# A change to a kernel

A Trainium2 kernel in raw Bass. Each change is traced through the code before it is run; then its result is given, and at the end why.

## The inputs

From the reference program:

~~~python
kernel_name = 'mk_conv_seq_d4_conv_nhwc256_r2_e030a0'
~~~

The reference program's inputs, by name, type and shape:

~~~text
x: float32 [4, 64, 128, 128]
L0_conv_w1: float32 [16, 64]
L0_conv_bn1_gamma: float32 [16]
L0_conv_bn1_beta: float32 [16]
L0_conv_bn1_mean: float32 [16]
L0_conv_bn1_var: float32 [16]
L0_conv_x_min: float32 [16, 4]
L0_conv_x_max: float32 [16, 4]
L0_conv_y_min: float32 [16, 4]
L0_conv_y_max: float32 [16, 4]
L0_conv_bn2_gamma: float32 [64]
L0_conv_bn2_beta: float32 [64]
L0_conv_bn2_mean: float32 [64]
L0_conv_bn2_var: float32 [64]
L1_conv_ln1_w: float32 [4, 64]
L1_conv_ln1_b: float32 [4, 64]
L1_conv_ln2_w: float32 [4, 64]
L1_conv_ln2_b: float32 [4, 64]
L1_conv_w1: float32 [4, 2, 64, 64]
L1_conv_w2: float32 [4, 2, 64, 64]
L1_conv_b1: float32 [4, 2, 64]
L1_conv_b2: float32 [4, 2, 64]
L1_conv_mlp_w1: float32 [4, 64, 256]
L1_conv_mlp_b1: float32 [4, 256]
L1_conv_mlp_w2: float32 [4, 256, 64]
L1_conv_mlp_b2: float32 [4, 64]
L2_conv_w1: float32 [16, 64]
L2_conv_bn1_gamma: float32 [16]
L2_conv_bn1_beta: float32 [16]
L2_conv_bn1_mean: float32 [16]
L2_conv_bn1_var: float32 [16]
L2_conv_x_min: float32 [16, 4]
L2_conv_x_max: float32 [16, 4]
L2_conv_y_min: float32 [16, 4]
L2_conv_y_max: float32 [16, 4]
L2_conv_bn2_gamma: float32 [64]
L2_conv_bn2_beta: float32 [64]
L2_conv_bn2_mean: float32 [64]
L2_conv_bn2_var: float32 [64]
L3_conv_w1: float32 [16, 64]
L3_conv_bn1_gamma: float32 [16]
L3_conv_bn1_beta: float32 [16]
L3_conv_bn1_mean: float32 [16]
L3_conv_bn1_var: float32 [16]
L3_conv_x_min: float32 [16, 4]
L3_conv_x_max: float32 [16, 4]
L3_conv_y_min: float32 [16, 4]
L3_conv_y_max: float32 [16, 4]
L3_conv_bn2_gamma: float32 [64]
L3_conv_bn2_beta: float32 [64]
L3_conv_bn2_mean: float32 [64]
L3_conv_bn2_var: float32 [64]
~~~

## The kernel

This version passes the check below. Parts that the changes do not touch are left out, as marked.

~~~python
from contextlib import ExitStack
import numpy as np
import concourse.bass as bass
from concourse import mybir
F32 = mybir.dt.float32
F16 = mybir.dt.float16
I32 = mybir.dt.int32
ALU = mybir.AluOpType
ACT = mybir.ActivationFunctionType
AX = mybir.AxisListType
P = 128
B, C = 4, 64
# ... lines 13 to 57 left out
def chain(eng, sem, count, ins):
    count[0] += 1
    ins.then_inc(sem, 1)
    eng.wait_ge(sem, count[0])
# ... lines 62 to 69 left out
def box_layer(nc, layer, const, w, turns, src, dst, zd, s_par, s_z_out):
    tag = f"box{layer}"
    par_before, z_before = layer * 16 * N_PAR, layer * 16 * UNITS // 4
    with ExitStack() as ctx:
        def sb(name, shape):
            return ctx.enter_context(nc.sbuf_tensor(f"{tag}_{name}", shape, F32))
# ... lines 76 to 105 left out
        s_step, s_sqrt, s_var = (sem(x) for x in ("step", "sqrt", "var"))
# ... lines 107 to 133 left out
        with nc.Block() as block:
# ... lines 135 to 178 left out
            def _(pool):
# ... lines 180 to 192 left out
                def make_raw(i, u):
                    if not is_first_group(i):
                        pool.wait_ge(s_taps, i * 3 + u - 2)
                    for axis in range(2):
                        e = edges[:, axis, :, bass.ds((i * 3 + u) * NB, NB)]
                        d = delta[:, axis, None, None, :].broadcast_to([P, 2, NB, P])
                        ins = nc.gpsimd.tensor_tensor(raw[:, u, 2 * axis:2 * axis + 2], d,
                                                      e[:, :, :, None].broadcast_to([P, 2, NB, P]), ALU.add)
# ... lines 201 to 216 left out
            def _(dve):
                n = [0]
                V = nc.vector
                def make_taps(i, u, part):
# ... lines 221 to 225 left out
                    elif part == 1:
# ... lines 227 to 234 left out
                V.tensor_scalar(inv1[:], bn1r[:, 1, :], BN1_EPS, None, ALU.add).then_inc(s_var1, 1)
                dve.wait_ge(s_sqrt1, 1)
                chain(dve, s_step, n, V.reciprocal(inv1[:], inv1[:]))
                chain(dve, s_step, n, V.tensor_tensor(inv1[:], inv1[:], bn1r[:, 0, :], ALU.mult))
# ... lines 239 to 242 left out
                V.tensor_scalar(inv1c[:], bn1c[:, 0:1], BN1_EPS, None, ALU.add).then_inc(s_var, 1)
                dve.wait_ge(s_sqrt, 1)
                chain(dve, s_step, n, V.reciprocal(inv1c[:], inv1c[:]))
                chain(dve, s_step, n, V.tensor_tensor(inv1c[:], inv1c[:], bn1c[:, 1:2], ALU.mult))
                chain(dve, s_step, n, V.tensor_tensor(bias1[:, 0:1], inv1c[:], bn1c[:, 2:3], ALU.mult))
                V.tensor_tensor(bias1[:, 1:2], bn1c[:, 3:4], bias1[:, 0:1], ALU.subtract).then_inc(s_bias1, 1)
                def second_bn():
                    dve.wait_ge(s_par, par_before + 16 * N_PAR)
                    V.tensor_scalar(t2[:, 0, :], bn2[:, 3, :], BN2_EPS, None, ALU.add).then_inc(s_var, 1)
                    dve.wait_ge(s_sqrt, 2)
                    chain(dve, s_step, n, V.reciprocal(t2[:, 0, :], t2[:, 0, :]))
                    chain(dve, s_step, n, V.tensor_tensor(t2[:, 0, :], t2[:, 0, :], bn2[:, 0, :], ALU.mult))
                    V.tensor_tensor(bias2, t2[:, 0, :], bn2[:, 2, :], ALU.mult)
                    V.tensor_tensor(t2[:, 1, :], edges[:, 0, 0, :], edges[:, 0, 1, :], ALU.subtract)
                    chain(dve, s_step, n, V.tensor_tensor(t2[:, 2, :], edges[:, 1, 0, :], edges[:, 1, 1, :],
                                                          ALU.subtract))
                    V.tensor_tensor(bias2, bn2[:, 1, :], bias2, ALU.subtract)
                    chain(dve, s_step, n, V.tensor_tensor(t2[:, 1, :], t2[:, 1, :], t2[:, 2, :], ALU.mult))
                    chain(dve, s_step, n, V.reciprocal(t2[:, 2, :], t2[:, 1, :]))
# ... lines 262 to 264 left out
                for t in range(0, UNITS, 2):
# ... lines 266 to 268 left out
                    V.tensor_scalar(zs[:, t % 4, :], banks[z_banks[t % 4]][:], bias1[:, 1:2], None, ALU.add
# ... lines 270 to 280 left out
                def group(i):
                    for l in range(steps(i)):
# ... lines 283 to 288 left out
                        V.tensor_tensor(summed[:, l % 2], pre[:, l % 2], res, ALU.add).then_inc(s_sum, 1)
# ... lines 290 to 294 left out
            def _(act):
# ... lines 296 to 334 left out
                def group(i):
                    for l in range(steps(i)):
# ... lines 337 to 344 left out
                        elif not is_first_group(i):
# ... lines 346 to 349 left out
            def _(pe):
# ... lines 351 to 359 left out
                def first(i, l):
# ... lines 361 to 363 left out
                    elif b == 0:
# ... lines 365 to 396 left out
        clear(nc, [s_par1, s_par_c, s_var1, s_sqrt1, s_w1, s_bias1, s_step, s_sqrt, s_var, s_z_mm, s_z_dve, s_z_act]
# ... lines 398 to 400 left out
def box_rows(nc, layer, const, w, src, dst, zd, s_par, s_z_out):
# ... lines 402 to 404 left out
    with ExitStack() as ctx:
        def sb(name, shape):
            return ctx.enter_context(nc.sbuf_tensor(f"{tag}_{name}", shape, F32))
# ... lines 408 to 435 left out
        s_step, s_sqrt, s_var = (sem(n) for n in ("step", "sqrt", "var"))
# ... lines 437 to 445 left out
        with nc.Block() as block:
# ... lines 447 to 473 left out
            def _(pool):
# ... lines 475 to 487 left out
                def make_raw(k):
                    if k >= 2:
                        pool.wait_ge(s_taps, k - 1)
                    for axis in range(2):
                        e = edges[:, axis, :, k * NB:(k + 1) * NB]
                        d = delta[:, axis, None, None, :].broadcast_to([P, 2, NB, P])
                        ins = nc.gpsimd.tensor_tensor(raw[:, k % 2, 2 * axis:2 * axis + 2], d,
                                                      e[:, :, :, None].broadcast_to([P, 2, NB, P]), ALU.add)
# ... lines 496 to 506 left out
            def _(dve):
# ... lines 508 to 522 left out
                V.tensor_scalar(inv1[:], bn1r[:, 1, :], BN1_EPS, None, ALU.add).then_inc(s_var1, 1)
                dve.wait_ge(s_sqrt1, 1)
                chain(dve, s_step, n, V.reciprocal(inv1[:], inv1[:]))
                chain(dve, s_step, n, V.tensor_tensor(inv1[:], inv1[:], bn1r[:, 0, :], ALU.mult))
# ... lines 527 to 530 left out
                V.tensor_scalar(inv1c[:], bn1c[:, 0:1], BN1_EPS, None, ALU.add).then_inc(s_var, 1)
                dve.wait_ge(s_sqrt, 1)
                chain(dve, s_step, n, V.reciprocal(inv1c[:], inv1c[:]))
                chain(dve, s_step, n, V.tensor_tensor(inv1c[:], inv1c[:], bn1c[:, 1:2], ALU.mult))
                chain(dve, s_step, n, V.tensor_tensor(bias1[:, 0:1], inv1c[:], bn1c[:, 2:3], ALU.mult))
                V.tensor_tensor(bias1[:, 1:2], bn1c[:, 3:4], bias1[:, 0:1], ALU.subtract).then_inc(s_bias1, 1)
                def second_bn():
                    dve.wait_ge(s_par, par_before + 16 * N_PAR)
                    V.tensor_scalar(t2[:, 0, :], bn2[:, 3, :], BN2_EPS, None, ALU.add).then_inc(s_var, 1)
                    dve.wait_ge(s_sqrt, 2)
                    chain(dve, s_step, n, V.reciprocal(t2[:, 0, :], t2[:, 0, :]))
                    chain(dve, s_step, n, V.tensor_tensor(t2[:, 0, :], t2[:, 0, :], bn2[:, 0, :], ALU.mult))
                    V.tensor_tensor(bias2, t2[:, 0, :], bn2[:, 2, :], ALU.mult)
                    V.tensor_tensor(t2[:, 1, :], edges[:, 0, 0, :], edges[:, 0, 1, :], ALU.subtract)
                    chain(dve, s_step, n, V.tensor_tensor(t2[:, 2, :], edges[:, 1, 0, :], edges[:, 1, 1, :],
                                                          ALU.subtract))
                    V.tensor_tensor(bias2, bn2[:, 1, :], bias2, ALU.subtract)
                    chain(dve, s_step, n, V.tensor_tensor(t2[:, 1, :], t2[:, 1, :], t2[:, 2, :], ALU.mult))
                    chain(dve, s_step, n, V.reciprocal(t2[:, 2, :], t2[:, 1, :]))
                    V.tensor_tensor(scale2, t2[:, 0, :], t2[:, 2, :], ALU.mult).then_inc(s_bn2, 1)
                def z_out(t):
# ... lines 552 to 554 left out
                    V.tensor_scalar(zs[:, t % 4], banks[z_banks[t % 2]][:], bias1[:, 1:2], None, ALU.add
# ... lines 556 to 574 left out
                for s in range(STEPS):
# ... lines 576 to 578 left out
                    V.tensor_tensor(summed[:, s % 2], pre[:, s % 2], res, ALU.add).then_inc(s_sum, 1)
# ... lines 580 to 677 left out
                    for j in range(NB):
                        mm = nc.tensor.matmul(banks[2 + s % 3][:, j * P:(j + 1) * P], taps[:, k % 3, 1, j, :],
                                              half1[:, s % 2, j, :], start=True, stop=True)
                    mm.then_inc(s_f2, 1)
                first(0)
                for s in range(STEPS):
                    if s + 1 < STEPS:
                        first(s + 1)
                    second(s)
        clear(nc, [s_par1, s_par_c, s_var1, s_sqrt1, s_w1, s_bias1, s_step, s_sqrt, s_var, s_turn, s_rows_dve, s_rows_act,
                   s_z_mm, s_z_dve, s_z_act] + s_image + s_z_ld
                  + [s_raw, s_clip, s_taps, s_bn2, s_f1, s_h1, s_f2, s_pre, s_sum, s_relu] + s_out)
        nc.all_engine_barrier()
GROUPS_K = (K + 2) // 3
GROUP_STEPS = 3 * B
N_PAR = 4 + 4 + 3
N_CHUNK = 17
GROUPS = C // 4
HB = 8
BLOCKS = P // HB
SH = 2 * HB
LOADS = 4
# ... lines 700 to 706 stand in the diff
ROOT_STEPS = 12
def image_of(n):
    return n // 8 * 2 + n % 2
def layer_of(n):
    return n // 2 % L
def fresh(n):
    return n < 0 or layer_of(n) == L - 1
# ... lines 714 to 722 stand in the diff
    if slot <= SPECTRUM_SLOT:
        return U_FORWARD + 4 * (slot - FORWARD_SLOT)
    if slot <= BACKWARD_SLOT:
        return min(U_SPECTRUM + slot - SPECTRUM_SLOT, U_BACKWARD)
    if slot <= NEXT_SLOTS[0]:
        return U_BACKWARD + 4 * (slot - BACKWARD_SLOT)
    return U_NEXT + sum(slot > s for s in NEXT_SLOTS)
def parts_in(q, s):
    return range(parts_before(4 * q + s), parts_before(4 * q + s + 1))
def chunk(i):
    return 1 if i == 0 else 4
def first_kw(i):
    return HALF if i == 0 else 4 * (i - 1)
def strip_row(k, u):
    return 112 - SH * k if u else SH * k
def block_row(q):
    return strip_row(q // 4, q // 2 % 2) + q % 2 * HB
def strip_pieces(k, u):
    if not u:
        return [(0, SH * k, SH)]
    return [(0, 113 - SH * k, SH)] if k else [(0, 113, SH - 1), (SH - 1, HALF, 1)]
def has_second(number):
    return 0 <= number < SETS * RUNS
def has_first(number):
    return 0 <= number < SETS * RUNS
FIRST_ROOT, END_ROOT = -7, SETS * RUNS - 1
def strips_of(r):
    if (r + 1) % SETS:
        order = ((1, 0, 3), (2, 0, 2), (1, 1, 1), (2, 1, 0))
    else:
        order = ((2, 0, 2), (1, 0, 1), (1, 1, 1), (2, 1, 0))
    return [(kind, u, lag) for kind, u, lag in order if (has_second(r + 1) if kind == 1 else has_first(r + 7))]
def strips_at(n, q):
# ... lines 756 to 761 stand in the diff
def root_step(nc, dve, step, n, view, j):
    V = nc.vector
    total, total_sq, v, r = (view(q) for q in range(4))
    if j:
        dve.wait_ge(step, n[0])
    if j == 0:
        ins = V.scalar_tensor_tensor(out=v, in0=total, scalar=-1.0 / (C * C), in1=total, op0=ALU.mult, op1=ALU.mult)
    elif j == 1:
        ins = V.scalar_tensor_tensor(out=v, in0=total_sq, scalar=1.0 / C, in1=v, op0=ALU.mult, op1=ALU.add)
    elif j == 2:
        ins = V.tensor_scalar(v, v, 0.0, LN_EPS, ALU.max, ALU.add)
    elif j == 3:
        ins = V.tensor_scalar(r.bitcast(I32), v.bitcast(I32), 1, None, ALU.logical_shift_right)
    elif j == 4:
        ins = V.tensor_scalar(r.bitcast(I32), r.bitcast(I32), -1.0, float(RSQRT_GUESS), ALU.mult, ALU.add)
    elif j in (5, 9):
        ins = V.tensor_tensor(total, r, r, ALU.mult)
    elif j == 6:
        ins = V.tensor_tensor(total, total, v, ALU.mult)
    elif j == 7:
        ins = V.scalar_tensor_tensor(out=total, in0=total, scalar=-10.0 / 3.0, in1=total, op0=ALU.add, op1=ALU.mult)
    elif j == 8:
        ins = V.scalar_tensor_tensor(out=r, in0=total, scalar=5.0, in1=r, op0=ALU.add, op1=ALU.mult)
    elif j == 10:
        ins = V.scalar_tensor_tensor(out=total, in0=total, scalar=-0.5 * CUBIC ** 3, in1=v, op0=ALU.mult, op1=ALU.mult)
    else:
        ins = V.scalar_tensor_tensor(out=r, in0=total, scalar=1.5 * CUBIC, in1=r, op0=ALU.add, op1=ALU.mult)
    n[0] += 1
    return ins.then_inc(step, 1)
def afno_layers(nc, const, w, src, dst):
    with ExitStack() as ctx:
        def sb(name, shape, dtype=F32):
            return ctx.enter_context(nc.sbuf_tensor(f"a_{name}", shape, dtype))
        def sem(name):
            s = ctx.enter_context(nc.semaphore(f"a_{name}"))
            sems.append(s)
            return s
        def psum(name, cols=BANK):
            return ctx.enter_context(nc.psum_tensor(f"a_{name}", [P, cols], F32))
        sems = []
        wide = psum("wide", 2 * BANK)
        turned, result = psum("turned"), psum("result")
        bank = [psum(f"bank{i}") for i in range(4)]
        x = sb("x", [P, P, C])
        y = [sb(f"y{i}", [P, C, P]) for i in range(2)]
        g = sb("g", [P, KW, 2, C])
        iy = g[:].rearrange("p k r c -> p (k r c)")[:, 0:C * P].rearrange("p (h c) -> p h c", c=C)
# ... lines 809 to 815 stand in the diff
        xf = sb("xf", [P, BANK])
        o1 = sb("o1", [P, BANK])
        o2 = sb("o2", [P, 3, 4, 2, C])
        mag = sb("mag", [P, 2, 4, 2, C])
        ends = sb("ends", [P, 2, 2, C])
        stat = sb("stat", [P, 4, SETS, 2, 2 * SH])
        ident, dft_w, dft_h, dft_hi, idft_e, idft_o, sym_e, sym_o = (
            sb(n, [P, P]) for n in ("ident", "dft_w", "dft_h", "dft_hi", "idft_e", "idft_o", "sym_e", "sym_o"))
        mix1_fold, mix2 = sb("mix1_fold", [P, L, P]), sb("mix2", [P, L, P])
        mix1_b, mix1_b0 = sb("mix1_b", [P, L]), sb("mix1_b0", [P, L])
        mix2_b = sb("mix2_b", [P, L, 2 * C])
        up_fold, up_b, up_b2 = sb("up_fold", [P, L, HID]), sb("up_b", [P, L, HC]), sb("up_b2", [P, L, HC])
        down, down_b = sb("down", [P, L, HC, C]), sb("down_b", [P, L])
        ln1, ln2 = sb("ln1", [P, L, 2]), sb("ln2", [P, L, 2])
        room = hidden[:].rearrange("p r j q -> p (r j q)")
        mix1, mix1_s = (room[:, i * L * P:(i + 1) * L * P].rearrange("p (l q) -> p l q", l=L) for i in range(2))
        up, up_s = (room[:, (2 + 2 * i) * L * P:(4 + 2 * i) * L * P].rearrange("p (l q) -> p l q", l=L) for i in range(2))
        centre = room[:, 6 * L * P:6 * L * P + P]
        s_const, s_wscaled, s_wfold, s_wready = (sem(n) for n in ("const", "wscaled", "wfold", "wready"))
        s_w = [sem(f"w{i}") for i in range(L)]
        s_raw = [sem(f"raw{i}") for i in range(2)]
        s_spill, s_reload = [sem(f"spill{i}") for i in range(8)], [sem(f"reload{i}") for i in range(8)]
        s_stage_out = [sem(f"stage_out{i}") for i in range(2)]
        s_stage = sem("stage")
        s_step, s_act_step = sem("step"), sem("act_step")
        s_sq, s_sq_read, s_root, s_y, s_fold = (sem(n) for n in ("sq", "sq_read", "root", "y", "fold"))
        s_zero, s_fw, s_g_dve, s_g_act = (sem(n) for n in ("zero", "fw", "g_dve", "g_act"))
        s_fh, s_xf, s_mix1, s_o1, s_mix2, s_o2 = (sem(n) for n in ("fh", "xf", "mix1", "o1", "mix2", "o2"))
        s_mag, s_top, s_masked, s_sym, s_ends = (sem(n) for n in ("mag", "top", "masked", "sym", "ends"))
        s_ih, s_iy = sem("ih"), [sem("iy_dve"), sem("iy_act")]
        s_iw, s_odd, s_even, s_x, s_x_up = (sem(n) for n in ("iw", "odd", "even", "x", "x_up"))
        s_y2, s_tr, s_yc, s_up, s_hid, s_down, s_delta, s_back, s_res = (
            sem(n) for n in ("y2", "tr", "yc", "up", "hid", "down", "delta", "back", "res"))
        def four(a):
# ... lines 850 to 855 stand in the diff
            i = fresh_count(n)
            return 16 * (SETS * i + k + 1 + (i + 1 if u else 0))
        def strip_of(n, k, u):
            row = strip_row(k, u)
            return stage[:, u] if fresh(n) else x[:, row:row + SH]
        def copy_spectrum(i, copy, negate, eng, step, count):
            ps, cs = four(bank[i % 4]), slice(4 * i, 4 * i + 4)
            re, im = ps[:, :, 0:KW].rearrange("p c k -> p k c"), ps[:, :, KW:P].rearrange("p c k -> p k c")
            copy(g[HALF:P, 1:KW - 1, 0, cs], im[HALF:P])
            chain(eng, step, count, negate(g[HALF:P, :, 1, cs], re[HALF:P]))
            copy(g[0:HALF + 1, :, 0, cs], re[0:HALF + 1])
            return copy(g[0:HALF + 1, 1:KW - 1, 1, cs], im[0:HALF + 1])
        def periods():
            for n in range(-2, RUNS + 1):
                for q in range(BLOCKS if n < RUNS else 2):
                    yield n, q
        def parts(n, q, s, inverse, forward, spectrum, backward):
            for u in parts_in(q, s):
                if u < U_FORWARD:
                    if 0 <= n < RUNS:
                        inverse(n, INVERSES // 2 + u)
                elif 0 <= n + 1 < RUNS:
                    if u < U_SPECTRUM:
                        forward(n + 1, u - U_FORWARD)
                    elif u < U_BACKWARD:
                        spectrum(n + 1, u - U_SPECTRUM)
                    elif u < U_NEXT:
                        backward(n + 1, u - U_BACKWARD)
                    else:
                        inverse(n + 1, u - U_NEXT)
        with nc.Block() as block:
            @block.sync
            def _(sp):
# ... lines 889 to 894 left out
                def spill(n, k, u):
                    row = strip_row(k, u)
                    sp.wait_ge(s_res, BLOCKS * n + 4 * k + 2 * u + 2)
# ... lines 898 to 900 left out
                def store_stage(n, k, u):
                    sp.wait_ge(s_stage, 2 * (SETS * fresh_count(n) + k) + u + 1)
                    for a, h, m in strip_pieces(k, u):
                        sp.dma_start(dst[image_of(n + 2)][:, h:h + m], stage[:, u, a:a + m]).then_inc(s_stage_out[u], 16)
                def reload(n, k, u):
                    row = strip_row(k, u)
                    if n >= 1:
                        sp.wait_ge(s_spill[2 * k + u], spilled(k, u, n - 1))
                        if not fresh(n - 1) and has_first(SETS * (n + 1) + k):
                            sp.wait_ge(s_y, 2 * (SETS * (n + 1) + k) + u + 1)
# ... lines 911 to 920 left out
                for n, q in periods():
                    if q == 0 and n >= 0 and n + 2 < RUNS and fresh(n):
                        load_raw(n)
                    if q % 4 == 3 and 0 <= n < RUNS:
                        spill(n, q // 4, 0)
                    if q % 4 == 3 and n + 2 < RUNS and fresh(n):
                        store_stage(n, q // 4, 0)
                    if q % 4 == 3:
                        m, k = (n, q // 4 - 1) if q >= 4 else (n - 1, SETS - 1)
                        if 0 <= m + 1 < RUNS:
                            for u in range(2):
                                reload(m + 1, k, u)
                    if q % 4 == 0:
                        m, k = (n, q // 4 - 1) if q else (n - 1, SETS - 1)
                        if -2 <= m and m + 2 < RUNS and fresh(m):
                            store_stage(m, k, 1)
                    if q % 4 == 1:
                        m, k = (n, q // 4 - 1) if q > 1 else (n - 1, SETS - 1)
                        if 0 <= m < RUNS:
                            spill(m, k, 1)
                for k in range(SETS):
                    for u in range(2):
                        sp.wait_ge(s_spill[2 * k + u], spilled(k, u, RUNS - 1))
            @block.gpsimd
            def _(pool):
                G = nc.gpsimd
                def inverse(n, j):
# ... lines 948 to 950 left out
                    if j == 0:
                        G.tensor_tensor(x[:, P - 1:P], x[:, P - 1:P], odd[:, HB - 1:HB], ALU.add)
                    G.tensor_tensor(x[:, lo:lo + m], x[:, lo:lo + m], odd[:, 0:m], ALU.subtract).then_inc(s_x_up, 1)
                def other(n, i):
                    pass
                def normalise(i):
                    if i % 4 == 0:
                        pool.wait_ge(s_root, i // 4 - 1 - FIRST_ROOT + 1)
                    if i >= 2:
                        pool.wait_ge(s_tr, i - 1)
                    row, r = block_row(i % BLOCKS), (i // 4 - 1) % SETS
                    r = stat[:, 3, r, 0, i % 4 * HB:(i % 4 + 1) * HB]
                    G.tensor_tensor(rows(y2[:, i % 2]), x[:, row:row + HB], r[:, :, None].broadcast_to([P, HB, C]),
                                    ALU.mult).then_inc(s_y2, 1)
                def next_y(n, k, u):
                    number = SETS * (n + 2) + k
                    pool.wait_ge(s_root, number - 7 - FIRST_ROOT + 1)
# ... lines 968 to 971 left out
                    std = stat[:, 3, (number - 7) % SETS, 1, u * SH:(u + 1) * SH][:, None, :]
                    to = upper[:] if u else y[n % 2][:, :, SH * k:SH * k + SH]
                    G.tensor_tensor(to, strip_of(n, k, u).rearrange("p h c -> p c h"), std.broadcast_to([P, C, SH]),
                                    ALU.mult).then_inc(s_y, 1)
                def fold(n, k, half):
                    number, m = SETS * (n + 2) + k, SH if k else SH - 1
                    yn, here = y[n % 2], slice(113 - SH * k, 113 - SH * k + m)
                    mirrored = slice(P - here.start, P - here.stop, -1)
                    if half == 0:
                        pool.wait_ge(s_y, 2 * number + 2)
                        if k == 0:
                            G.tensor_copy(yn[:, :, HALF:HALF + 1], upper[:, :, SH - 1:SH])
                        G.tensor_tensor(yn[:, :, here], yn[:, :, mirrored], upper[:, :, 0:m], ALU.subtract)
                    else:
                        G.tensor_tensor(yn[:, :, mirrored], yn[:, :, mirrored], upper[:, :, 0:m], ALU.add
                                        ).then_inc(s_fold, 1)
                def spectrum(n, t):
                    for j in ((t - 3,) if t < N_CHUNK + 1 else (t - 3, t - 2)):
                        if 0 <= j < N_CHUNK:
                            masked(n, j)
                def masked(n, j):
                    before, mask = N_CHUNK * n, mag[:, j % 2, :, 0]
# ... lines 994 to 1002 left out
                    ins.then_inc(s_masked, 1)
                for n, q in periods():
                    Q = BLOCKS * n + q
                    m, k = (n, q // 4 - 1) if q >= 4 else (n - 1, SETS - 1)
                    comes = -2 <= m and m + 2 < RUNS
                    for s in range(4):
                        parts(n, q, s, inverse, other, spectrum, other)
                        if s == 0 and 0 <= Q + 2 < BLOCKS * RUNS:
                            normalise(Q + 2)
# ... lines 1012 to 1018 left out
            def _(dve):
                count = [0]
# ... lines 1021 to 1028 left out
                for l in range(L):
# ... lines 1030 to 1032 left out
                    V.scalar_tensor_tensor(out=mix1_b0[:, l:l + 1], in0=bank[l][:, P + HID:P + HID + 1], scalar=float(P),
                                           in1=mix1_b[:, l:l + 1], op0=ALU.mult, op1=ALU.add)
                    V.tensor_tensor(up_b2[:, l], bank[l][:, P + HID + 1:P + HID + 1 + HC], up_b[:, l], ALU.add
                                    ).then_inc(s_wready, 1)
                def inverse(n, j):
# ... lines 1038 to 1043 left out
                    V.tensor_tensor(x[:, here], ev, x[:, here], ALU.add)
                    V.tensor_tensor(x[:, lo:lo + m], ev[:, ::-1][:, 0:m], x[:, lo:lo + m], ALU.add).then_inc(s_even, 1)
# ... lines 1046 to 1048 left out
                    V.tensor_tensor(x[:, row], od[:, 0:m][:, ::-1], x[:, row], ALU.add).then_inc(s_x, 1)
                def forward(n, i):
                    if i % 2 == 0:
# ... lines 1052 to 1058 left out
                        copy_spectrum(i, V.tensor_copy, lambda o, a: V.tensor_scalar(o, a, -1.0, None, ALU.mult),
                                      dve, s_step, count).then_inc(s_g_dve, 1)
                def spectrum(n, t):
                    m1, before = y[n % 2], N_CHUNK * n
# ... lines 1063 to 1067 left out
                    if 0 <= j < N_CHUNK:
                        k = chunk(j)
                        dve.wait_ge(s_mix2, before + j + 1)
                        if j >= 3:
                            dve.wait_ge(s_masked, before + j - 2)
                        V.tensor_tensor(o2[:, j % 3, 0:k].rearrange("p k r c -> p k (r c)"), four(bank[3])[:, 0:k],
                                        mix2_b[:, layer_of(n), None, :].broadcast_to([P, k, P]), ALU.add
# ... lines 1075 to 1079 left out
                    for j in ((t - 3,) if t < N_CHUNK + 1 else (t - 3, t - 2)):
                        if 0 <= j < N_CHUNK:
                            masks(n, j)
                def masks(n, j):
                    before = N_CHUNK * n
                    k, top = chunk(j), mag[:, j % 2, :, 0]
                    dve.wait_ge(s_mag, before + j + 1)
                    V.tensor_tensor(top[:, 0:k], top[:, 0:k], mag[:, j % 2, 0:k, 1], ALU.max).then_inc(s_top, 1)
# ... lines 1088 to 1090 left out
                    if i % 2 == 0:
                        dve.wait_ge(s_ih, GROUPS * n + i + 1)
                        V.tensor_copy(iy[:, :, 4 * i:4 * i + 4], four(bank[i % 4]).rearrange("p c h -> p h c")
                                      ).then_inc(s_iy[0], 1)
                def residual(i):
                    row = block_row(i % BLOCKS)
                    dve.wait_ge(s_back, i + 1)
                    V.tensor_tensor(x[:, row:row + HB], rows(turned), x[:, row:row + HB], ALU.add).then_inc(s_res, 1)
                def sum_up(r, kind, u):
                    if kind == 1:
                        n, k = divmod(r + 1, SETS)
                        dve.wait_ge((s_x, s_x_up)[u], INVERSES * n + 2 * k + 2)
                        row = strip_row(k, u)
                        strip = x[:, row:row + SH]
                    else:
                        n, k = divmod(r + 7, SETS)
                        n -= 2
                        if fresh(n):
                            dve.wait_ge(s_stage, 2 * (SETS * fresh_count(n) + k) + u + 1)
                        else:
                            dve.wait_ge(s_res, BLOCKS * n + 4 * k + 2 * u + 2)
                        strip = strip_of(n, k, u)
# ... lines 1113 to 1131 stand in the diff
                    if 0 <= Q - 2 < BLOCKS * RUNS:
# ... lines 1133 to 1143 stand in the diff
                count = [0]
                with nc.allow_non_contiguous_dma("small weights"):
                    act.dma_start(centre, const[CENTRE]).then_inc(s_const, 16)
                    for l in range(L):
                        loads = []
                        for t, n in ((mix1, "w1"), (mix2, "w2")):
                            for i in range(2):
                                for j in range(2):
                                    loads.append((t[i * C:(i + 1) * C, l, j * C:(j + 1) * C], w[n][l, (i + j) % 2]))
                        for t, n in ((ln1, "ln1"), (ln2, "ln2")):
                            for i in range(2):
                                loads.append((t[i * C:(i + 1) * C, l, 0:1], w[n + "_w"][l].rearrange("(c a) -> c a", a=1)))
                            loads.append((t[0:C, l, 1:2], w[n + "_b"][l].rearrange("(c a) -> c a", a=1)))
                        loads.append((mix1_b[:, l:l + 1], w["b1"][l].rearrange("r (c a) -> (r c) a", a=1)))
                        loads.append((mix2_b[:, l], w["b2"][l].rearrange("r c -> (r c)").partition_broadcast(P)))
                        for i in range(2):
                            loads.append((up[i * C:(i + 1) * C, l], w["mlp_w1"][l]))
                        loads.append((up_b[:, l], w["mlp_b1"][l].rearrange("(j p) -> p j", p=P)))
                        loads.append((down[:, l], w["mlp_w2"][l].rearrange("(j p) c -> p j c", p=P)))
                        for i in range(2):
                            loads.append((down_b[i * C:(i + 1) * C, l:l + 1], w["mlp_b2"][l].rearrange("(c a) -> c a", a=1)))
                        assert len(loads) == N_WLOAD
                        for o, i in loads:
                            act.dma_start(o, i).then_inc(s_w[l], 16)
                def inverse(n, j):
                    act.wait_ge(s_iw, INVERSES * n + j + 1)
                    act.wait_ge(s_x_up, INVERSES * n + j)
                    A(odd[:].rearrange("p h c -> p (h c)"), bank[2 * (j % 2) + 1][:], ACT.Copy).then_inc(s_odd, 1)
                def forward(n, i):
                    if i % 2 == 1:
# ... lines 1174 to 1176 left out
                        copy_spectrum(i, lambda o, a: A(o, a, ACT.Copy), lambda o, a: A(o, a, ACT.Copy, scale=-1.0),
                                      act, s_act_step, count).then_inc(s_g_act, 1)
                def spectrum(n, t):
                    before, l = N_CHUNK * n, layer_of(n)
                    j = t - 1
                    if 0 <= j < N_CHUNK:
                        cols = chunk(j) * P
                        if j == 0:
                            act.wait_ge(s_wready, l + 1)
                        act.wait_ge(s_mix1, before + j + 1)
                        if j >= 1:
                            act.wait_ge(s_mix2, before + j)
                        first = 0
                        if j == 1:
                            A(o1[:, 0:1], bank[2][:, 0:1], ACT.Relu, bias=mix1_b0[:, l:l + 1])
                            first = 1
                        A(o1[:, first:cols], bank[2][:, first:cols], ACT.Relu, bias=mix1_b[:, l:l + 1]
                          ).then_inc(s_o1, 1)
                    if t < N_CHUNK:
                        cols = chunk(t) * P
                        act.wait_ge(s_fh, before + t + 1)
                        if t >= 1:
                            act.wait_ge(s_mix1, before + t)
                        A(xf[:, 0:cols], bank[0][:, 0:cols], ACT.Copy).then_inc(s_xf, 1)
                def magnitude(n, t):
                    before, j = N_CHUNK * n, t - 2
# ... lines 1203 to 1208 stand in the diff
                def other(n, i):
                    pass
                def backward(n, i):
                    if i % 2 == 1:
                        act.wait_ge(s_ih, GROUPS * n + i + 1)
                        A(iy[:, :, 4 * i:4 * i + 4], four(bank[i % 4]).rearrange("p c h -> p h c"), ACT.Copy
                          ).then_inc(s_iy[1], 1)
                def gelu(i, j):
                    l = layer_of(i // BLOCKS)
                    act.wait_ge(s_up, HC * i + j + 1)
                    if j == 0 and i >= 2:
                        act.wait_ge(s_down, i - 1)
                    A(hidden[:, i % 2, j], wide[:], ACT.Gelu, bias=up_b2[:, l, j:j + 1]).then_inc(s_hid, 1)
                def operand(i):
                    act.wait_ge(s_tr, i + 1)
                    if i >= 2:
                        act.wait_ge(s_up, HC * (i - 1))
                    A(yc[:, i % 2], turned[:], ACT.Copy).then_inc(s_yc, 1)
                def mlp_delta(i):
                    l = layer_of(i // BLOCKS)
                    act.wait_ge(s_down, i + 1)
                    if i >= 1:
                        act.wait_ge(s_back, i)
                    A(delta[:], result[:], ACT.Identity, bias=down_b[:, l:l + 1]).then_inc(s_delta, 1)
                def square(r, kind, u):
                    if kind == 1:
                        n, k = divmod(r + 1, SETS)
                        act.wait_ge((s_x, s_x_up)[u], INVERSES * n + 2 * k + 2)
                        row = strip_row(k, u)
                        strip = x[:, row:row + SH]
                    else:
                        n, k = divmod(r + 7, SETS)
                        n -= 2
                        if fresh(n):
                            act.wait_ge(s_stage, 2 * (SETS * fresh_count(n) + k) + u + 1)
                        else:
# ... lines 1245 to 1253 stand in the diff
                        act.wait_ge(s_raw[n % 2], 16 * LOADS * (fresh_count(n) // 2 + 1))
                    if number:
                        act.wait_ge(s_y, 2 * number - 2 + u + 1)
                    if fresh_count(n) or k:
                        act.wait_ge(s_stage_out[u], staged(k - 1, u, n) if k else 16 * (SETS + u) * fresh_count(n))
                    for a, h, m in strip_pieces(k, u):
                        ins = A(stage[:, u, a:a + m], y[n % 2][:, :, h:h + m].rearrange("p c h -> p h c"), ACT.Copy)
                    ins.then_inc(s_stage, 1)
                for n, q in periods():
                    Q = BLOCKS * n + q
                    mlp = 0 <= Q < BLOCKS * RUNS
                    if 0 <= Q + 1 < BLOCKS * RUNS:
                        operand(Q + 1)
                    if mlp:
                        gelu(Q, 0)
                    if q % 4 == 3 and n + 2 < RUNS and fresh(n):
# ... lines 1270 to 1287 stand in the diff
                            fill_stage(m, k, 1)
            @block.tensor
            def _(pe):
                M = nc.tensor.matmul
                pe.wait_ge(s_const, 16 * 9)
                for l in range(L):
                    pe.wait_ge(s_wscaled, 2 * l + 2)
                    M(bank[l][:, 0:P], centre, mix1_s[:, l], start=True, stop=True)
                    M(bank[l][:, P:P + HID], centre, up_s[:, l], start=True, stop=True)
                    M(bank[l][:, P + HID:P + HID + 1], mix1[0:C, l], ln1[0:C, l, 1:2], start=True, stop=True)
                    for j in range(HC):
                        mm = M(bank[l][:, P + HID + 1 + j:P + HID + 2 + j], up[0:C, l, j * P:(j + 1) * P], ln2[0:C, l, 1:2],
                               start=True, stop=True)
                    mm.then_inc(s_wfold, 1)
                def inverse(n, j):
                    if j == 0:
                        pe.wait_ge(s_iy[0], GROUPS // 2 * (n + 1))
                        pe.wait_ge(s_iy[1], GROUPS // 2 * (n + 1))
                    elif j >= 2:
                        pe.wait_ge(s_x, INVERSES * n + j - 1)
                    ev, od = bank[2 * (j % 2)], bank[2 * (j % 2) + 1]
                    low = P - HB - HB * j + 1
                    M(ev[:], idft_e[:], iy[:, HB * j:HB * j + HB], start=True, stop=True)
# ... lines 1311 to 1314 left out
                def forward(n, i):
                    if i == 0:
                        pe.wait_ge(s_fold, SETS * (n + 1))
# ... lines 1318 to 1328 left out
                def spectrum(n, t):
                    before, l = N_CHUNK * n, layer_of(n)
                    j = t - 2
                    if 0 <= j < N_CHUNK:
# ... lines 1333 to 1340 left out
                    if 0 <= j < N_CHUNK:
# ... lines 1342 to 1346 left out
                    if t < N_CHUNK:
# ... lines 1348 to 1357 left out
                    if t == 8:
                        pe.wait_ge(s_masked, before + 2)
                        M(bank[1][:, 0:2 * C], sym_e[:], ends[:, :, 0, :], start=True, stop=False)
                        M(bank[1][:, 0:2 * C], sym_o[:], ends[:, :, 1, :], start=False, stop=True).then_inc(s_sym, 1)
                def backward(n, i):
                    if i == 0:
                        pe.wait_ge(s_masked, N_CHUNK * (n + 1))
# ... lines 1365 to 1370 left out
                def mlp_up(i, j):
                    l = layer_of(i // BLOCKS)
# ... lines 1373 to 1380 left out
                def mlp_down(i, j):
                    l = layer_of(i // BLOCKS)
                    pe.wait_ge(s_hid, HC * i + j + 1)
                    if i:
                        pe.wait_ge(s_delta, i)
                    for half in range(2):
                        mm = M(result[half * C:(half + 1) * C, :], down[:, l, j, :],
                               hidden[:, i % 2, j, half * BANK:(half + 1) * BANK], start=j == 0, stop=j == HC - 1)
                    if j == HC - 1:
                        mm.then_inc(s_down, 1)
                def turn(i):
                    pe.wait_ge(s_y2, i + 1)
                    if i:
                        pe.wait_ge(s_yc, i)
                    if i >= 4:
                        pe.wait_ge(s_res, i - 3)
                    for h in range(HB // 2):
                        mm = nc.tensor.transpose(turned[:, h * P:(h + 1) * P], y2[:, i % 2, h * P:(h + 1) * P], ident[:])
                    mm.then_inc(s_tr, 1)
                def turn_back(i):
                    pe.wait_ge(s_delta, i + 1)
                    pe.wait_ge(s_yc, min(i + 4, BLOCKS * RUNS))
                    if i + 4 > BLOCKS * RUNS:
                        pe.wait_ge(s_res, i)
                    for k in range(HB // 2):
                        mm = nc.tensor.transpose(turned[:, k * P:(k + 1) * P], delta[:, k * P:(k + 1) * P], ident[:])
                    mm.then_inc(s_back, 1)
                for n, q in periods():
                    Q = BLOCKS * n + q
                    mlp = 0 <= Q < BLOCKS * RUNS
                    if mlp:
                        mlp_up(Q, 0)
# ... lines 1413 to 1425 stand in the diff
                    parts(n, q, 3, inverse, forward, spectrum, backward)
        clear(nc, sems)
        nc.all_engine_barrier()
LAYER_INPUTS = {
    "L0_conv": ["w1", "bn1_gamma", "bn1_beta", "bn1_mean", "bn1_var", "x_min", "x_max", "y_min", "y_max",
                "bn2_gamma", "bn2_beta", "bn2_mean", "bn2_var"],
    "L1_conv": ["ln1_w", "ln1_b", "ln2_w", "ln2_b", "w1", "w2", "b1", "b2", "mlp_w1", "mlp_b1", "mlp_w2", "mlp_b2"],
}
LAYER_INPUTS["L2_conv"] = LAYER_INPUTS["L3_conv"] = LAYER_INPUTS["L0_conv"]
def build(nc, ins, out):
    const = ins["constants"]
    part = {t: {n: ins[f"{t}_{n}"] for n in names} for t, names in LAYER_INPUTS.items()}
    def scratch(name, shape):
        return nc.dram_tensor(name, shape, F32, kind="Internal").ap()
    turned = [scratch(f"turned{i}", [B, P, C, P]) for i in range(3)]
    rows = scratch("rows", [B, P, P, C])
    z = [scratch(f"z{i}", [B, K, P, P]) for i in range(3)]
    x = ins["x"]
    def edges(w, p, q):
        return w | {"p_max": w[p + "_max"], "p_min": w[p + "_min"], "q_max": w[q + "_max"], "q_min": w[q + "_min"]}
    def from_turned(t):
        return {"pcq": lambda b: t[b], "half": lambda b, h: t[b, h * HALF:(h + 1) * HALF].rearrange("w c h -> c w h")}
# ... lines 1448 to 1457 left out
def kernel(**inputs):
# ... lines 1459 to 1464 left out
    aps = {n: nc.dram_tensor(f"in_{n}", a.shape, mybir.dt.from_np(a.dtype), kind="ExternalInput").ap()
           for n, a in arrays.items()}
    out = nc.dram_tensor("out", (B, C, P, P), F32, kind="ExternalOutput").ap()
# ... lines 1468 to 1470 left out
~~~

## The check

Each version is built for the chip and then run in the instruction-level simulator with its race detector on. The run must end, and the outputs must be finite and agree with the reference within bounds. A version can fail by a data race, a semaphore race, a deadlock, NaN or inf, wrong values, a read of memory that it has not written, or a refusal by the build. The simulator fills memory that was never written with NaN and refuses most reads of bytes that still belong to an earlier tile. The race detector takes semaphore waits and drains, with what follows from them, as order. Queue order serves between TensorE's matmuls and transposes, except in the row-tile case below; on another engine it does not order a compute instruction's write after an earlier compute instruction's read, whatever the distance. It also counts as data races, when nothing orders them, two engines on one PSUM bank and 32-partition quadrant, reads included; two matmuls from different row tiles of one tiling mode into one bank and quadrant; and two Pool instructions in which different Q7 cores both read or both write the same 16 partitions, the cores being counted from each operand's start partition. A wait on an engine's compute instruction covers its earlier compute instructions. Most reads of SBUF or PSUM bytes last written under another tensor's name are refused, padding included.

## Change 1, to the kernel above

~~~diff
--- before.py
+++ after.py
@@ -700,7 +700,6 @@
 INVERSES = HALF // HB
 SETS = 4
 RUNS = B * L
-SQ = 1
 N_WLOAD = 22
 RSQRT_GUESS = 0x5F3759DF
 CUBIC = 3.0 / 8.0
@@ -714,9 +713,9 @@
 def fresh_count(n):
     return sum(fresh(m) for m in range(-2, n) if m + 2 < RUNS)
 U_INVERSE, U_FORWARD, U_SPECTRUM, U_BACKWARD, U_NEXT, U_END = 0, 4, 20, 39, 55, 59
-REST_SLOTS = (3, 9, 17, 18)
+REST_SLOTS = (3, 7, 17, 18)
 FORWARD_SLOT, SPECTRUM_SLOT, BACKWARD_SLOT = 19, 23, 44
-NEXT_SLOTS = (48, 49, 53, 57)
+NEXT_SLOTS = (48, 49, 51, 53)
 def parts_before(slot):
     if slot <= FORWARD_SLOT:
         return sum(slot > s for s in REST_SLOTS)
@@ -756,6 +755,8 @@
     r = SETS * n + (q + 2) // 4
     lag = (1 - q) % 4
     return [(r, kind, u) for kind, u, at in strips_of(r) if at == lag] if FIRST_ROOT <= r < END_ROOT else []
+def in_mag(r, kind, u):
+    return (r + 1) % SETS == 0 and (kind, u) == (1, 1)
 def squares_before(r, kind=None, u=None):
     n = sum(len(strips_of(m)) for m in range(FIRST_ROOT, r))
     return n if kind is None else n + [(k, v) for k, v, _ in strips_of(r)].index((kind, u))
@@ -809,7 +810,7 @@
         hidden = sb("hidden", [P, 2, HC, 2 * BANK])
         delta = sb("delta", [P, BANK])
         y2, yc = sb("y2", [P, 2, BANK]), sb("yc", [P, 2, BANK])
-        sq = sb("sq", [P, SQ, SH, C])
+        sq = sb("sq", [P, SH, C])
         odd = sb("odd", [P, HB, C])
         upper = sb("upper", [P, C, SH])
         stage = sb("stage", [P, 2, SH, C])
@@ -850,6 +851,8 @@
             return a.rearrange("p (a b) -> p a b", a=4)
         def rows(a):
             return a.rearrange("p (h c) -> p h c", c=C)
+        def squares_of(r, kind, u):
+            return mag[:].rearrange("p t k r c -> p (t k r) c") if in_mag(r, kind, u) else sq[:]
         def spilled(k, u, n):
             return 16 * (n + 1) * len(strip_pieces(k, u))
         def staged(k, u, n):
@@ -1113,19 +1116,21 @@
                     i = squares_before(r, kind, u)
                     V.tensor_reduce(stat[:, 0, r % SETS, kind - 1, u * SH:(u + 1) * SH], strip, AX.X, ALU.add)
                     dve.wait_ge(s_sq, i + 1)
-                    V.tensor_reduce(stat[:, 1, r % SETS, kind - 1, u * SH:(u + 1) * SH], sq[:, i % SQ], AX.X, ALU.add
+                    V.tensor_reduce(stat[:, 1, r % SETS, kind - 1, u * SH:(u + 1) * SH], squares_of(r, kind, u), AX.X, ALU.add
                                     ).then_inc(s_sq_read, 1)
-                def root(r):
+                def root(r, js):
                     lo, hi = 0 if has_second(r + 1) else 1, 2 if has_first(r + 7) else 1
-                    dve.wait_ge(s_sq_read, squares_before(r + 1))
-                    if has_second(r - 3):
-                        dve.wait_ge(s_y2, 4 * (r - 3) + 4)
-                    if has_first(r + 3):
-                        dve.wait_ge(s_y, 2 * (r + 3) + 2)
-                    for j in range(ROOT_STEPS):
+                    if js[0] == 0:
+                        dve.wait_ge(s_sq_read, squares_before(r + 1))
+                        if has_second(r - 3):
+                            dve.wait_ge(s_y2, 4 * (r - 3) + 4)
+                        if has_first(r + 3):
+                            dve.wait_ge(s_y, 2 * (r + 3) + 2)
+                    for j in js:
                         root_step(nc, dve, s_step, count, lambda p: stat[:, p, r % SETS, lo:hi, :], j)
-                    dve.wait_ge(s_step, count[0])
-                    dve.sem_inc(s_root, 1)
+                        if j == ROOT_STEPS - 1:
+                            dve.wait_ge(s_step, count[0])
+                            dve.sem_inc(s_root, 1)
                 for n, q in periods():
                     Q, r = BLOCKS * n + q, SETS * n + q // 4
                     parts(n, q, 0, inverse, forward, spectrum, backward)
@@ -1133,11 +1138,16 @@
                         residual(Q - 2)
                     for s in range(1, 4):
                         parts(n, q, s, inverse, forward, spectrum, backward)
-                        if s == (3 if q == 5 else 1):
+                        if s == (3 if q in (5, 12) else 1):
                             for strip in strips_at(n, q):
                                 sum_up(*strip)
-                            if q % 4 == 1 and FIRST_ROOT <= r < END_ROOT:
-                                root(r)
+                        if FIRST_ROOT <= r < END_ROOT:
+                            if q in (1, 13) and s == 1:
+                                root(r, range(ROOT_STEPS))
+                            if (q, s) in ((5, 3), (9, 2)):
+                                root(r, range(ROOT_STEPS // 2))
+                            if (q, s) in ((6, 1), (9, 3)):
+                                root(r, range(ROOT_STEPS // 2, ROOT_STEPS))
             @block.scalar
             def _(act):
                 A = nc.scalar.activation
@@ -1203,6 +1213,8 @@
                     if 0 <= j < N_CHUNK:
                         k = chunk(j)
                         act.wait_ge(s_o2, before + j + 1)
+                        if j == 0 and n:
+                            act.wait_ge(s_sq_read, squares_before(SETS * n - 1, 1, 1) + 1)
                         if j >= 2:
                             act.wait_ge(s_masked, before + j - 1)
                         A(mag[:, j % 2, 0:k], o2[:, j % 3, 0:k], ACT.Abs).then_inc(s_mag, 1)
@@ -1245,9 +1257,11 @@
                             act.wait_ge(s_res, BLOCKS * n + 4 * k + 2 * u + 2)
                         strip = strip_of(n, k, u)
                     i = squares_before(r, kind, u)
-                    if i >= SQ:
-                        act.wait_ge(s_sq_read, i - SQ + 1)
-                    A(sq[:, i % SQ], strip, ACT.Square).then_inc(s_sq, 1)
+                    if in_mag(r, kind, u):
+                        act.wait_ge(s_masked, N_CHUNK * n)
+                    elif i:
+                        act.wait_ge(s_sq_read, i)
+                    A(squares_of(r, kind, u), strip, ACT.Square).then_inc(s_sq, 1)
                 def fill_stage(n, k, u):
                     number = SETS * (n + 2) + k
                     if k == 0:
@@ -1270,18 +1284,25 @@
                         fill_stage(n, q // 4, 0)
                     parts(n, q, 0, inverse, forward, spectrum, backward)
                     parts(n, q, 0, other, other, magnitude, other)
+                    if q != 12:
+                        for strip in strips_at(n, q):
+                            square(*strip)
                     parts(n, q, 1, inverse, forward, spectrum, backward)
-                    for strip in strips_at(n, q):
-                        square(*strip)
+                    if q == BACKWARD_SLOT // 4 - 1:
+                        parts(n, q, 1, other, other, magnitude, other)
                     if mlp:
                         gelu(Q, 1)
-                    parts(n, q, 1, other, other, magnitude, other)
+                    if q != BACKWARD_SLOT // 4 - 1:
+                        parts(n, q, 1, other, other, magnitude, other)
                     parts(n, q, 2, inverse, forward, spectrum, backward)
                     if 0 <= Q - 1 < BLOCKS * RUNS:
                         mlp_delta(Q - 1)
                     parts(n, q, 2, other, other, magnitude, other)
                     parts(n, q, 3, inverse, forward, spectrum, backward)
                     parts(n, q, 3, other, other, magnitude, other)
+                    if q == 12:
+                        for strip in strips_at(n, q):
+                            square(*strip)
                     if q % 4 == 0:
                         m, k = (n, q // 4 - 1) if q else (n - 1, SETS - 1)
                         if -2 <= m and m + 2 < RUNS and fresh(m):
@@ -1413,13 +1434,15 @@
                     parts(n, q, 0, inverse, forward, spectrum, backward)
                     if 0 <= Q - 2 < BLOCKS * RUNS:
                         turn_back(Q - 2)
-                    if 0 <= Q - 1 < BLOCKS * RUNS:
+                    if 0 <= Q - 1 < BLOCKS * RUNS and not 4 <= q < 12:
                         mlp_down(Q - 1, 0)
                     parts(n, q, 1, inverse, forward, spectrum, backward)
                     if mlp:
                         mlp_up(Q, 1)
                     parts(n, q, 2, inverse, forward, spectrum, backward)
                     if 0 <= Q - 1 < BLOCKS * RUNS:
+                        if 4 <= q < 12:
+                            mlp_down(Q - 1, 0)
                         mlp_down(Q - 1, 1)
                     if 0 <= Q + 2 < BLOCKS * RUNS:
                         turn(Q + 2)
~~~

### Trace

1. Hunks in order.
 - `SQ` is removed.
 - `REST_SLOTS` and `NEXT_SLOTS` move inverse parts to earlier slots.
 - `in_mag` is new: it is true for strip (1,1) of each r with (r+1)%4==0.
 - `sq` loses its `SQ` dimension, and `squares_of` picks `mag` or `sq`.
 - `sum_up` reads `squares_of`.
 - `root` takes a list of steps and is split at q=5/6 and q=9.
 - The DVE sums of q=12 move to s=3.
 - `magnitude` gains a wait on `s_sq_read`.
 - `square` gains a wait on `s_masked` for the `mag` case.
 - ACT order: squares move ahead of part 1, or to the end of the period at q=12; one magnitude moves ahead of `gelu(Q, 1)` at q=10.
 - PE: `mlp_down(Q-1, 0)` moves later for 4 <= q < 12.

2. Constants. INVERSES = 64/8 = 8, SETS = 4, BLOCKS = 16. `image_of` uses n//8 for pairs of images, so L = 4 and RUNS = 16. `parts` in period n runs the late inverses of run n, and `forward`, `spectrum`, `backward` and the first four inverses of run n+1.

3. Slots. `NEXT_SLOTS = (48, 49, 51, 53)` puts inverses 0..3 of run n+1 at (q,s) = (12,0), (12,1), (12,3), (13,1). `REST_SLOTS = (3, 7, 17, 18)` puts inverses 4..7 at (0,3), (1,3), (4,1), (4,2). Could an earlier square now outrun its inverse on ACT? The kind-1 square at q=14 needs `s_x` = 8n+4, given by slot 53. At q=2 it needs 8n+6, given by slot 7. At q=6 it needs 8n+8, given by slot 18. At q=12 the squares come after part 3 and need 8n+2, given by slot 49. Each inverse stands earlier in its queues, so this closes.

4. Kind-2 squares now precede part 1. At q=11 the square of r=4n+3 (k=2, u=0) needs `s_res` = 16n+10, given by residual 16n+9, which is `Q - 2` of that period. Its chain is `turn_back`, `s_delta` from ACT at q=10, and `s_yc` from `operand(Q+1)` at the head of q=11. None of these stands after the square on ACT, so it cannot block itself.

5. Root split. The first half for r=4n+1 is at (5,3) after its sums, the second at (6,1), where q//4 is still 1. `root_step` with j=6 waits `step` at `n[0]`, and `chain` shares the same counter on the same engine, so the values agree. Pool's `normalise(Q+2)` at q=6 needs that root; DVE at slots 24 and 25 (t=1, 2) needs no mask from Pool yet. For r=4n+2, (9,2) and (9,3) precede `normalise` at q=10. The place of `next_y` on Pool is among lines left out; nothing printed contradicts it.

6. `mlp_down(Q-1, 0)` still precedes `mlp_down(Q-1, 1)`, and both precede the `s_down` increment that `mlp_delta(Q-1)` reads after part 2. The group in `result` keeps start on j=0 and stop on the last j. ACT's `gelu(Q-1, ...)` stood in the previous period. Closed.

7. Shape of the `mag` view. `mag` is [P,2,4,2,C]: 2·4·2 = 16 rows of 64, the shape [P, SH, C] of `sq`. The write by ACT and the read by DVE are SBUF accesses legal for both. The footprint shrinks or stays, so no space sum is due.

8. Is `mag` free when ACT squares into it? `square` waits `act.wait_ge(s_masked, N_CHUNK * n)`, with n = (r+1)//4. For run N the last mask makes the count 17·(N+1), so this value is one run short. The earlier line `act.wait_ge((s_x, s_x_up)[u], INVERSES * n + 2 * k + 2)` requires inverse outputs of run N, which need `backward(N)`, and PE's `backward` starts with `pe.wait_ge(s_masked, N_CHUNK * (n + 1))`. So the run's masks are done through that chain, and the data is safe.

9. Which period holds the `mag` square of run N? r = 4N-1. `strips_at(n, q)` gives r = 4n + (q+2)//4; with q=12 the quotient is 3, so 4n+3 = 4N-1 and n = N-1. The lag is (1-12)%4 = 1, which is the lag of (1,1) in the `else` order. So it is period N-1, q=12.

10. Which period holds `magnitude(N, ...)`? `parts` calls `spectrum(n + 1, u - U_SPECTRUM)`, so it is also period N-1, at slots 23 onward; t=2 (j=0) is slot 25, that is q=6, s=1. That is before q=12 of the same period on the same ACT queue.

11. The new line in `magnitude`: `if j == 0 and n: act.wait_ge(s_sq_read, squares_before(SETS * n - 1, 1, 1) + 1)`. For n=1 it names r=3, strip (1,1). Does it really name a later read? `squares_before`: r=-7..-2 have kind 2 only, since `has_second(r + 1)` fails, giving 2 each, 12 in all. r=-1, 0, 1, 2 have 4 each, giving 28. In r=3 the order is (2,0), (1,0), (1,1), index 2. The value is 30+1 = 31.

12. What can `s_sq_read` hold in period 0 at q=6? Sums through r=1 give 12 + 3·4 = 24, and the (1,0) sum of r=2 at q=6 makes 25. Each later sum waits `dve.wait_ge(s_sq, i + 1)` from a square behind the blocked instruction on ACT. The 31st increment needs the square at period 0, q=12. The Trainium skill's PSUM page calls the ScalarE queue strict FIFO, and the wait holds everything behind it.

13. Could another engine supply the increment? `s_sq_read` is incremented only in `sum_up`, once per strip, in DVE's order. The missing square also needs `s_x_up` of run 1's inverse, which needs run 1's masks, which need this very magnitude. The cycle closes on data as well as on queue order. Run 0 escapes by `and n`; run 1 always meets the wait.

14. Weighing: slots, root halves, `mlp_down` order and the reuse of `mag` hold on the printed lines. The wait in `magnitude` names the read of the coming square rather than of the preceding one, and ACT stops at 25 of 31 on every schedule. The forecast is that the kernel hangs in period 0.

Verdict before the run: it deadlocks (chance of passing: 3 in 100).

### Result

The version deadlocked.

~~~text
DeadlockException: Deadlock detected!
simulate(): machine quiescent with 12 timeline(s) still parked — deadlock:
  Core 0: ACT waits for DVE, DVE waits for ACT.
  The program has branches, so an instruction said to be still to come may never run.
  Core 0: ACT is stuck at I-13230 (Activation, kernel.py:1220): a_sq_read (Sem181) is 25 and must be >= 31. DVE I-5922 (TensorReduce, kernel.py:1119) would add 1, but comes 15 instructions after I-5894, where DVE is stuck; 230 more instructions would add to it.
  Core 0: DVE is stuck at I-5894 (TensorTensor, kernel.py:1090): a_mag (Sem195) is 17 and must be >= 18. ACT I-13230 (Activation, kernel.py:1220) would add 1, but ACT is stuck at it; 254 more instructions would add to it.
  Core 0: PE is stuck at I-21015 (EventSemaphore, just before kernel.py:1358): a_o1 (Sem192) is 19 and must be >= 20. ACT I-13233 (Activation, kernel.py:1203) would 
~~~

## Trying a fix

Steps 11 to 13 found it: ACT I-13230 holds `a_sq_read` at 25 of 31, while DVE I-5894 needs `a_mag` 18 from that activation. The message is cut in PE's line. The wait must name the previous `mag` square, `SETS` earlier; only its index is wrong.

~~~diff
--- before.py
+++ after.py
@@ -1215,5 +1215,5 @@
                         act.wait_ge(s_o2, before + j + 1)
                         if j == 0 and n:
-                            act.wait_ge(s_sq_read, squares_before(SETS * n - 1, 1, 1) + 1)
+                            act.wait_ge(s_sq_read, squares_before(SETS * (n - 1) - 1, 1, 1) + 1)
                         if j >= 2:
                             act.wait_ge(s_masked, before + j - 1)
~~~

For run 1 the wait becomes 12 + 2 + 1 = 15, reached in period -1 at q=12; later runs likewise name a read made one period earlier, and run 0 stays excluded. The read still precedes every overwrite of `mag`. The short `s_masked` count in `square` is covered by the inverse chain. The main risk is a hidden stall where the later half of a root meets `next_y` on Pool, whose placement is left out. Chance of passing: 88 in 100.

The patched version passed the check.

The run confirms that the earlier index ends the deadlock and that the feared stall at `next_y`, a risk resting on left-out lines, does not occur in the simulator. The patched version was not run on a chip. The patch cures the fault and gives up no part of the change. The `N_CHUNK * n` in `square` could be raised to `N_CHUNK * (n + 1)`, since the order now rests on the inverse chain. No hunk was tested alone.

## Why change 1 failed

A wait may name only an increment whose producing work does not stand behind the wait on the same in-order queue. The rule comes from the code's order and from the Trainium skill's PSUM page, which gives the ScalarE queue as strict FIFO. Before the change `mag` held no squares, so `magnitude` needed no wait on `s_sq_read`, and `square`, besides the waits for its input strip, waited only for reads of earlier squares. A chip would hang too.

The trace in hindsight. The forecast was right. Steps 10 to 12 hold and decided it. Step 13 holds too and finds a second closure through data: run 1's inverse needs 34 masks, which need this magnitude. Step 8 noted the square's `s_masked` wait one run short and closed it through `backward`; the deadlock does not test that, and the patched version keeps the short count and passes. Step 5 left the place of `next_y` open, on left-out lines; the patched version keeps that root split.

To carry over. When a scratch buffer is shared between a pipelined stage and a later user of it, count which run's read the new wait names, and check that nothing the increment needs, directly or through another engine, stands behind the wait on the waiting engine's own queue.
